# A change to a kernel

A Trainium2 kernel in raw Bass. Each change is traced through the code before it is run; then its result is given, and at the end why.

## The inputs

The reference program's inputs, by name, type and shape:

~~~text
x: float32 [1250, 1024]
src: int32 [20000]
dst: int32 [20000]
edge_type_8: int32 [20000]
L0_gnn_rms_w: float32 [1024]
L0_gnn_W_down: float32 [1024, 256]
L0_gnn_Wl: float32 [256, 256]
L0_gnn_Wr: float32 [256, 256]
L0_gnn_att: float32 [4, 64]
L0_gnn_W_up: float32 [256, 1024]
L1_gnn_W: float32 [1024, 1024]
L1_gnn_a: float32 [1, 2048]
L2_gnn_weight: float32 [8, 1024, 1024]
L2_gnn_root: float32 [1024, 1024]
L2_gnn_bias: float32 [1024]
L2_gnn_w_gate: float32 [2048, 1024]
L2_gnn_b_gate: float32 [1024]
L3_gnn_W: float32 [1024, 1024]
L3_gnn_b: float32 [1024]
~~~

## The kernel

This version passes the check below. Parts that the changes do not touch are left out, as marked.

~~~python
import concourse.bass as bass
from concourse import mybir
from contextlib import ExitStack
F32 = mybir.dt.float32
F32R = mybir.dt.float32r
F16 = mybir.dt.float16
I32 = mybir.dt.int32
ALU = mybir.AluOpType
ACT = mybir.ActivationFunctionType
AX = mybir.AxisListType
P = 128
N = 1250
D = 1024
E = 20000
NT = -(-N // P)
NP = NT * P
TAIL = N - (NT - 1) * P
KD = D // P
HALF = 512
R = 8
# ... lines 21 to 24 left out
SB = 32
NS = NP // SB
CA = EC + NT
CH2 = CA // 2
WG = -(-NS // 3)
LQ = -(-((E + NP + NS * (P - 1)) // P) // 4)
LS = 4 * LQ
CW = NP // 4
# ... lines 33 to 35 left out
AL = 320
PUTS_A1 = 72
BF16 = mybir.dt.bfloat16
QT = 4
QE = QT * P
# ... lines 41 to 46 stand in the diff
class Phase(ExitStack):
    def __init__(self, nc):
        super().__init__()
        self.nc, self.sems = nc, []
        self.callback(self.clear)
    def sem(self, name):
        self.sems.append(self.nc.alloc_semaphore(name))
        return self.sems[-1]
# ... lines 55 to 57 left out
class Count:
    def __init__(self, sem):
        self.sem, self.n = sem, 0
# ... lines 61 to 64 left out
class LayerNormRelu:
    def __init__(self, ctx, nc, tag, ps, deep=2, bufs=None):
        def sem(name):
            return ctx.sem(f"{tag}_{name}")
        def sb(name, shape, dt):
            return ctx.enter_context(nc.sbuf_tensor(f"{tag}_{name}", shape, dt))
        self.nc, self.ps, self.deep = nc, ps, deep
        self.h, self.hi, self.lo = bufs if bufs is not None else (
            sb("h", [P, 2, D], F32), sb("hi", [P, 2, KD, P], F32R), sb("lo", [P, 2, KD, P], F32R))
# ... lines 74 to 76 left out
        self.lo_ready = sem("lo_ready")
        self.used = sem("used")
        self.h_read = sem("h_read")
    def turn(self, pe, ident, b):
        pe.wait_ge(self.h_ready, b + 1)
        for half in range(2):
            if b >= self.deep:
                pe.wait_ge(self.lo_ready, 2 * (b - self.deep) + half + 1)
# ... lines 85 to 88 left out
    def part_hi(self, act, b):
        for half in range(2):
            act.wait_ge(self.turned, 2 * b + half + 1)
            if b >= 2 and half == 0:
                act.wait_ge(self.used, b - 1)
            self.nc.scalar.activation(self.hi[:, b % 2, 4 * half:4 * half + 4, :].rearrange("p k n -> p (k n)"),
                                      self.ps[2 * (b % self.deep) + half][:, :], ACT.Copy).then_inc(self.hi_ready, 1)
    def part_lo(self, dve, b):
        for half in range(2):
            dve.wait_ge(self.hi_ready, 2 * b + half + 1)
            self.nc.vector.tensor_tensor(self.lo[:, b % 2, 4 * half:4 * half + 4, :].rearrange("p k n -> p (k n)"),
                                         self.ps[2 * (b % self.deep) + half][:, :],
                                         self.hi[:, b % 2, 4 * half:4 * half + 4, :].rearrange("p k n -> p (k n)").bitcast(F32),
                                         ALU.subtract).then_inc(self.lo_ready, 1)
    def product(self, pe, b, w_hi, w_lo, banks, width=D, w_ready=None, between=None):
# ... lines 104 to 118 left out
class Norm:
    def __init__(self, nc, sb):
        self.nc = nc
        self.parts, self.mv = sb("parts", [P, NT, 2, 6]), sb("mv", [P, NT, 2])
        self.var, self.std = sb("var", [P, NT]), sb("std", [P, NT])
        self.rstd, self.shift = sb("rstd", [P, NT]), sb("shift", [P, NT])
    def begin(self, ctx, tag):
        self.s_var, self.s_std = ctx.sem(tag + "_var"), ctx.sem(tag + "_std")
        self.s_rstd, self.s_ready = ctx.sem(tag + "_rstd"), ctx.sem(tag + "_norm_ready")
# ... lines 128 to 138 left out
    def part_var(self, cols):
        self.nc.vector.tensor_scalar_add(self.var[:, cols], self.mv[:, cols, 1], LN_EPS).then_inc(self.s_var, 1)
    def part_vector(self, dve, cols, i):
        dve.wait_ge(self.s_std, i + 1)
        self.nc.vector.reciprocal(self.rstd[:, cols], self.std[:, cols]).then_inc(self.s_rstd, 1)
        dve.wait_ge(self.s_rstd, i + 1)
        self.nc.vector.scalar_tensor_tensor(out=self.shift[:, cols], in0=self.mv[:, cols, 0], scalar=-1.0, in1=self.rstd[:, cols],
                                            op0=ALU.mult, op1=ALU.mult).then_inc(self.s_ready, 1)
    def part_scalar(self, act, cols, i):
        act.wait_ge(self.s_var, i + 1)
        self.nc.scalar.activation(self.std[:, cols], self.var[:, cols], ACT.Sqrt).then_inc(self.s_std, 1)
    def scalar(self, act):
        act.wait_ge(self.s_var, 1)
        self.nc.scalar.activation(self.std[:, :], self.var[:, :], ACT.Sqrt).then_inc(self.s_std, 1)
        act.wait_ge(self.s_ready, 1)
def act_h(nc, act, ln, X, s, b):
    if b >= 2:
        act.wait_ge(ln.turned, 2 * (b - 2) + 2)
    nc.scalar.activation(ln.h[:, b % 2, :], X[:, b, :], ACT.Relu, bias=s.shift[:, b:b + 1],
                         scale=s.rstd[:, b:b + 1]).then_inc(ln.h_ready, 1)
class Weights:
    def __init__(self, ctx, nc, tag, dram, width=D, slots=4, stage=None):
        def sem(name):
            return ctx.sem(f"{tag}_{name}")
        self.nc, self.dram, self.slots = nc, dram, slots
        self.stage = ctx.enter_context(nc.sbuf_tensor(f"{tag}_stage", [P, slots, width], F32)) if stage is None else stage
        self.hi = ctx.enter_context(nc.sbuf_tensor(f"{tag}_hi", [P, KD, width], F32R))
        self.lo = ctx.enter_context(nc.sbuf_tensor(f"{tag}_lo", [P, KD, width], F32R))
        self.loaded = [sem(f"loaded{i}") for i in range(slots)]
        self.hi_out = sem("hi_out")
        self.lo_out = sem("lo_out")
    def load(self, sp, ks=range(KD)):
        for k in ks:
            if k >= self.slots:
                sp.wait_ge(self.lo_out, k - self.slots + 1)
            sp.dma_start(self.stage[:, k % self.slots, :], self.dram[k * P:(k + 1) * P, :]).then_inc(self.loaded[k % self.slots], 16)
    def part_hi(self, act, k):
        act.wait_ge(self.loaded[k % self.slots], 16 * (k // self.slots + 1))
        self.nc.scalar.activation(self.hi[:, k, :], self.stage[:, k % self.slots, :], ACT.Copy).then_inc(self.hi_out, 1)
    def part_lo(self, dve, k):
        dve.wait_ge(self.hi_out, k + 1)
        self.nc.vector.tensor_tensor(self.lo[:, k, :], self.stage[:, k % self.slots, :], self.hi[:, k, :].bitcast(F32),
                                     ALU.subtract).then_inc(self.lo_out, 1)
def row_broadcast(dram_row, width):
    return dram_row.rearrange("(a n) -> a n", a=1).to_broadcast([P, width])
def nodes_phase(nc, a, t, cst, X, ps, keep, st):
    with Phase(nc) as ctx:
        def sb(name, shape, dt=F32):
            return ctx.enter_context(nc.sbuf_tensor("e_" + name, shape, dt))
        def sem(name):
            return ctx.sem("e_" + name)
        ident, tri, along16 = cst["ident"], cst["tri"], cst["along16"]
        ln = LayerNormRelu(ctx, nc, "n0", ps, deep=1)
# ... lines 192 to 209 left out
        prod, acc = sb("prod", [P, 3 * CA]), sb("acc", [P, 3 * CA])
# ... lines 211 to 213 left out
        many, tiles, tiles16 = sb("many", [P, 1]), sb("tiles", [P, 1]), sb("tiles16", [P, 1], F16)
        base16, first = sb("base16", [P, NS], F16), sb("first", [P, 1])
# ... lines 216 to 220 left out
        RING = 6
# ... lines 222 to 233 left out
        s_w, s_edges, s_rms = sem("w_in"), sem("edges_in"), sem("rms_in")
# ... lines 235 to 240 left out
        s_tab = [sem(f"tab{i}") for i in range(XB)]
        s_chain = sem("v_chain")
# ... lines 243 to 247 left out
        s_spot, s_put, s_listed, s_ones = sem("spots_ready"), sem("puts_ready"), sem("listed"), sem("ones_set")
# ... lines 249 to 251 left out
        GROUPS = [range(g, min(g + 4, CA)) for g in range(0, CA, 4)]
# ... lines 253 to 371 left out
                nc.vector.tensor_scalar(keep["last"][:, :], ps[1][:, 65:65 + NS], -1.0, None, ALU.add)
# ... lines 373 to 629 left out
def softmax_phase(nc, a, t, cst, ps, keep):
    with Phase(nc) as ctx:
        def sb(name, shape, dt=F32):
            return ctx.enter_context(nc.sbuf_tensor("m_" + name, shape, dt))
        def sem(name):
            return ctx.sem("m_" + name)
# ... lines 636 to 638 left out
        NG, NX, NO, EARLY = 8, 4, 4, 16
# ... lines 640 to 653 left out
        s_chain = sem("v_chain")
# ... lines 655 to 710 left out
        def _(dve):
            chain = Count(s_chain)
# ... lines 713 to 722 left out
                nc.vector.tensor_tensor(oh[:, t0:t1, :], cst["along16"][:, 0:SB].unsqueeze(1).to_broadcast([P, t1 - t0, SB]),
                                        keep["dls16"][:, t0:t1].unsqueeze(2).to_broadcast([P, t1 - t0, SB]), ALU.is_equal).then_inc(s_oh, 1)
# ... lines 725 to 753 left out
            dve.wait_ge(s_eo, LQ)
            for c in range(HD):
                nc.vector.tensor_tensor_scan(hist[:, :, c], f[:, :], hist[:, :, c], 0.0, ALU.mult, ALU.add).then_inc(s_scan, 1)
            dve.wait_ge(s_scan, HD)
        @block.tensor
        def _(pe):
            def one_hots(n):
                pe.wait_ge(s_oh, 1 if 4 * n + 3 < EARLY else 2)
                if n >= 1:
                    pe.wait_ge(s_oht, n)
                for i in range(4):
                    last_ = nc.tensor.matmul(rep[i * SB:(i + 1) * SB, i * P:(i + 1) * P], oh[:, 4 * n + i, :], ident16[:, :], start=True, stop=True)
                last_.then_inc(s_rep, 1)
# ... lines 767 to 780 left out
            for i in range(LQ + 2):
# ... lines 782 to 803 left out
                if i < LQ:
                    pe.wait_ge(s_lg, i + 1)
                    if i >= 2:
                        pe.wait_ge(s_exp, i - 1)
# ... lines 808 to 814 stand in the diff
        def sem(name):
            return ctx.sem("u_" + name)
        ident, along16 = cst["ident"], cst["along16"]
        lsrc, bqs, dls, last, hist = keep["lsrc"], keep["bqs"], keep["dls"], keep["last"], keep["hist"]
        NR = 3
        tab = sb("tab", [P, NS, HD])
        den = sb("den", [P, NS])
        comb = sb("comb", [P, 2, H, P], F32R)
# ... lines 823 to 829 stand in the diff
        s_w, s_whi, s_wlo, s_tab, s_tab_g = sem("wu_in"), sem("wu_hi_out"), sem("wu_lo_out"), sem("tab_in"), sem("tab_in_g")
        s_norm, s_aT, s_hi, s_lo, s_up, s_xadd = sem("agg_normed"), sem("agg_turned"), sem("agg_hi"), sem("agg_lo"), sem("up_done"), sem("x_added")
        s_one, s_cmm, s_cout = sem("one_hots"), sem("counted"), sem("counts_copied")
        s_out = [sem(f"pairs_out{r}") for r in range(NR)]
# ... lines 834 to 854 stand in the diff
            for s in range(MINE, NS):
                n = nc.gpsimd.value_load(last[0:1, s:s + 1], min_val=0, max_val=LS - 1)
                pool.dma_start(tab[:, s, :], hist[:, bass.ds(n, 1), :].rearrange("p n d -> p (n d)")).then_inc(s_tab_g, 16)
        @block.scalar
# ... lines 859 to 865 stand in the diff
                    act.wait_ge(s_cmm, 4 * m + x + 1)
                    nc.scalar.activation(pairs[:, m % NR, x, :], ps[4 + x][:, 0:CW], ACT.Copy).then_inc(s_cout, 1)
                if m == FIRST - 4:
                    act.wait_ge(s_w, 32)
                    nc.scalar.activation(wu_hi[:, :, :], wu[:, :, :], ACT.Copy).then_inc(s_whi, 1)
                b = step_at(m)
                if 0 <= b < NT:
                    act.wait_ge(s_aT, b + 1)
# ... lines 874 to 879 stand in the diff
            def link(ins):
                chain.up(ins)
                dve.wait_ge(s_chain, chain.n)
            def one_hots(m):
                if m >= NR:
                    dve.wait_ge(s_cmm, 4 * (m - NR + 1))
# ... lines 886 to 893 stand in the diff
                    last_ = nc.vector.tensor_tensor(X[:, b, n * HALF:(n + 1) * HALF], X[:, b, n * HALF:(n + 1) * HALF], ps[2 + n][:, :], ALU.add)
                last_.then_inc(s_xadd, 1)
                dve.wait_ge(s_xadd, b + 1)
                st.tile(X, b, link)
            link(nc.vector.tensor_copy(srcf[:, :], lsrc[:, :]))
            link(nc.vector.tensor_scalar(quarter[:, :], srcf[:, :], float(CW), None, ALU.is_ge))
# ... lines 900 to 908 stand in the diff
                    nc.vector.tensor_copy(rowf[:, 0:1], row_i[:, :])
                    link(nc.vector.tensor_copy(lastf[:, :], last[:, :]))
                    link(nc.vector.tensor_scalar(rowf[:, 1:2], rowf[:, 0:1], float(LS // 2), None, ALU.add))
# ... lines 912 to 914 left out
                    nc.vector.tensor_copy(keep["sel"][:, :, 0], upto[:, :, 0])
                    link(nc.vector.tensor_tensor(keep["sel"][:, :, 1:NS], upto[:, :, 1:NS], upto[:, :, 0:NS - 1], ALU.subtract))
                if m == FIRST - 3:
                    dve.wait_ge(s_tab, 16 * MINE)
                    dve.wait_ge(s_tab_g, 16 * (NS - MINE))
                    link(nc.vector.tensor_scalar(den[:, :], tab[:, :, DH], 1e-16, None, ALU.add))
                    link(nc.vector.reciprocal(den[:, :], den[:, :]))
                    for g in range(NT // 2):
                        cut = slice(8 * g, 8 * g + 8)
                        nc.vector.tensor_tensor(tab[:, cut, 0:DH], tab[:, cut, 0:DH], den[:, cut].unsqueeze(2).to_broadcast([P, 8, DH]), ALU.mult).then_inc(s_norm, 1)
                    dve.wait_ge(s_whi, 1)
                    nc.vector.tensor_tensor(wu_lo[0:DH, :, :], wu[0:DH, :, :], wu_hi[0:DH, :, :].bitcast(F32), ALU.subtract).then_inc(s_wlo, 1)
                k = step_at(m)
                if 0 <= k - 1 < NT:
                    b = k - 1
                    dve.wait_ge(s_hi, b + 1)
                    nc.vector.tensor_tensor(comb[DH:P, b % 2, :, :].rearrange("p h (s d) -> p h s d", d=SB), ps[b % 2][DH:P, :].rearrange("p (s h d) -> p h s d", h=H, d=SB),
# ... lines 932 to 937 stand in the diff
                pe.wait_ge(s_norm, b // 2 + 1)
                if b >= 2:
                    pe.wait_ge(s_lo, b - 1)
# ... lines 941 to 944 left out
            def up(b):
                if b == 0:
                    pe.wait_ge(s_wlo, 1)
# ... lines 948 to 950 left out
                for h in range(H):
                    for n in range(2):
                        nc.tensor.matmul(ps[2 + n][:, :], comb[:, b % 2, h, :], wu_hi[:, h, n * HALF:(n + 1) * HALF], start=(h == 0), stop=False)
# ... lines 954 to 962 stand in the diff
                k = step_at(m)
                if 0 <= k < NT:
# ... lines 965 to 1125 stand in the diff
                                in_=keep["rec"][0:EP, c, :], in_offset=None).then_inc(done, 16)
    pool.wait_ge(done, 16 * len(columns))
def neighbour_phase(nc, a, t, cst, X, ps, st, h1, al, ar, dinv, keep):
    with Phase(nc) as ctx:
        def sb(name, shape, dt=F32):
            return ctx.enter_context(nc.sbuf_tensor("q_" + name, shape, dt))
        def sem(name):
            return ctx.sem("q_" + name)
# ... lines 1134 to 1149 left out
        s_off, s_whole, s_deg, s_root = sem("self_off"), sem("counts_copied"), sem("deg_done"), sem("deg_root")
        s_row, s_rowout = sem("al_turned"), sem("al_row_out")
        s_chain, s_u, s_ex, s_pr = sem("v_chain"), sem("u_ready"), sem("ex_ready"), sem("p_ready")
        s_phi, s_plo, s_hhi, s_hlo = sem("p_hi_out"), sem("p_lo_out"), sem("h1_hi_out"), sem("h1_lo_out")
        s_agg, s_neg, s_en, s_x, s_out = sem("agg_done"), sem("neg_ready"), sem("exp_ready"), sem("x_ready"), sem("x_out")
        s_bank, s_listed = sem("banks_read"), sem("listed")
        block = ctx.enter_context(nc.Block())
        @block.sync
        def _(sp):
            def counts_in(b):
                cols = t["counts"].rearrange("(k p) n -> p k n", p=P)[:, :, b * P:(b + 1) * P]
                sp.dma_start(p[:, b % CB, :, :], cols).then_inc(s_p[b % CB], 16)
            for b in range(CB):
                counts_in(b)
            for b in range(NT):
# ... lines 1165 to 1167 left out
                if b >= 2:
                    sp.wait_ge(s_x, b - 1)
                    sp.dma_start(t["x2"][(b - 2) * P:(b - 1) * P, :], X[:, b - 2, :]).then_inc(s_out, 16)
            for b in range(NT - 2, NT):
                sp.wait_ge(s_x, b + 1)
                sp.dma_start(t["x2"][b * P:(b + 1) * P, :], X[:, b, :]).then_inc(s_out, 16)
            sp.wait_ge(s_out, 16 * NT)
# ... lines 1175 to 1217 left out
        def _(dve):
            chain = Count(s_chain)
# ... lines 1220 to 1316 left out
def relations_phase(nc, a, t, cst, X, ps, st, keep):
    with Phase(nc) as ctx:
        def sb(name, shape, dt=F32):
            return ctx.enter_context(nc.sbuf_tensor("r_" + name, shape, dt))
        def sem(name):
            return ctx.sem("r_" + name)
        ident, along, bq = cst["ident"], cst["along"], keep["bq"]
# ... lines 1324 to 1327 left out
        WS, YB, GB, CB, HB = 4, 3, 2 * QT, 2, 6
        weight, root, gate = a["L2_gnn_weight"], a["L2_gnn_root"], a["L2_gnn_w_gate"]
# ... lines 1330 to 1334 left out
        FIRST = [R * NT + 3, 2 * R * NT + 3]
# ... lines 1336 to 1339 left out
        stage = sb("stage", [P, WS, HALF])
        w_hi, w_lo = sb("w_hi", [P, KD, HALF], F32R), sb("w_lo", [P, KD, HALF], F32R)
# ... lines 1342 to 1353 left out
        s_w, s_whi, s_wlo, s_wfree = [sem(f"w_in{i}") for i in range(WS)], sem("w_hi_out"), sem("w_lo_out"), sem("w_used")
        s_prod, s_yev, s_dev, s_yout = sem("products"), sem("y_copied"), sem("u_or_z_read"), [sem(f"y_out{i}") for i in range(YB)]
        s_meta, s_split, s_bias, s_u0 = sem("list_in"), sem("list_split"), sem("gate_bias_in"), sem("bias_in")
        s_chain = sem("v_chain")
        s_oh, s_cmm, s_cadd = sem("one_hots"), sem("counted"), sem("counts_added")
# ... lines 1359 to 1435 left out
            def w_part(n):
                act.wait_ge(s_w[n % WS], 16 * (n // WS + 1))
                if n >= KD:
                    act.wait_ge(s_wfree, n - KD + 1)
                nc.scalar.activation(w_hi[:, n % KD, :], stage[:, n % WS, :], ACT.Copy).then_inc(s_whi, 1)
# ... lines 1441 to 1494 left out
            def w_part(n):
                dve.wait_ge(s_whi, n + 1)
                nc.vector.tensor_tensor(w_lo[:, n % KD, :], stage[:, n % WS, :], w_hi[:, n % KD, :].bitcast(F32), ALU.subtract).then_inc(s_wlo, 1)
            def one_hots(i, u):
                cols = slice(i * QT, (i + 1) * QT)
                nc.vector.tensor_tensor(oht[:, u, :].rearrange("p (t r) -> p t r", r=R), along[:, 0:R].unsqueeze(1).to_broadcast([P, QT, R]),
                                        meta[:, cols, 2].unsqueeze(2).to_broadcast([P, QT, R]), ALU.is_equal)
                return nc.vector.tensor_tensor(oh[:, u, :].rearrange("p (t d) -> p t d", d=P), along[:, :].unsqueeze(1).to_broadcast([P, QT, P]),
                                               dl[:, cols].unsqueeze(2).to_broadcast([P, QT, P]), ALU.is_equal)
            def count(i):
                if i >= CB:
                    dve.wait_ge(s_cmm, i - CB + 1)
                one_hots(i, i % CB).then_inc(s_oh, 1)
# ... lines 1508 to 1671 left out
def tail_phase(nc, a, t, cst, X, x_at, ps, st, dinv, out):
    with Phase(nc) as ctx:
        def sb(name, shape, dt=F32):
            return ctx.enter_context(nc.sbuf_tensor("z_" + name, shape, dt))
        def at_next():
            return -(-nc.sbuf_base // 32) * 32
        def placed(name, shape, dt, offset):
            return nc.alloc_sbuf_tensor_at("z_" + name, shape, dt, offset=offset)
        def sem(name):
            return ctx.sem("z_" + name)
        ident = cst["ident"]
        st.begin(ctx, "l3s")
        stage = sb("stage", [P, 4, D])
        wa_hi, wa_lo = sb("wa_hi", [P, KD, HALF], F32R), sb("wa_lo", [P, KD, HALF], F32R)
        h = sb("h", [P, 2, D])
        hi, lo = sb("hi", [P, 2, KD, P], F32R), sb("lo", [P, 2, KD, P], F32R)
# ... lines 1688 to 1697 left out
        ln = LayerNormRelu(ctx, nc, "l3", ps, bufs=(h, hi, lo))
        arrived = [sem("in0"), sem("in1")]
        s_turn, s_hi, s_lo, s_mm, s_th, s_z, s_x, s_out = (sem(n) for n in (
            "turned", "hi_out", "lo_out", "product_done", "tanh_ready", "z_ready", "x_ready", "x3_out"))
        s_in, s_wturn, s_whi, s_wlo, s_bias = [sem(f"w_in{o}") for o in range(KD)], sem("w_turned"), sem("w_hi_out"), sem("w_lo_out"), sem("bias_in")
# ... lines 1703 to 1705 left out
        s_chain = sem("v_chain")
        EARLY, LATE = slice(0, 8), slice(8, NT)
# ... lines 1708 to 1770 left out
            def w_part(g):
                act.wait_ge(s_wturn, g + 1)
                nc.scalar.activation(group(g)[2], w_bank(g)[:, :].rearrange("p (k n) -> p k n", n=P), ACT.Copy).then_inc(s_whi, 1)
# ... lines 1774 to 1825 left out
            def w_part(g):
                dve.wait_ge(s_whi, g + 1)
                nc.vector.tensor_tensor(group(g)[3], w_bank(g)[:, :].rearrange("p (k n) -> p k n", n=P), group(g)[2].bitcast(F32), ALU.subtract).then_inc(s_wlo, 1)
# ... lines 1829 to 1914 left out
        def _(pe):
# ... lines 1916 to 1976 left out
            for b in range(1, NT):
# ... lines 1978 to 1981 left out
                for k in range(KD):
                    if k % 4 == 0:
                        pe.wait_ge(ln.lo_ready, 2 * b + k // 4 + 1)
                    half_step(b, k, 0)
                    last = half_step(b, k, 1)
                last.then_inc(ln.used, 1)
# ... lines 1988 to 1999 left out
def constants(nc, cst, t):
    with Phase(nc) as ctx:
# ... lines 2002 to 2010 left out
        def _(pool):
            nc.gpsimd.iota(pads[:, :, :], pattern=[[0, LT], [0, REC]], base=0, channel_multiplier=R).then_inc(s_pads, 1)
            nc.gpsimd.memset(cst["ident"][:, :], 0.0).then_inc(s_set, 1)
# ... lines 2014 to 2016 left out
            nc.gpsimd.memset(cst["tri"][:, :], 1.0).then_inc(s_set, 1)
# ... lines 2018 to 2025 left out
        def _(dve):
# ... lines 2027 to 2030 left out
            nc.vector.tensor_copy(cst["along"][:, :], along_i[:, :])
def gnn_kernel(nc, a, out, stop=None):
    t = {"xl": nc.dram_tensor("t_xl", [NP, XL], F32, kind="Internal").ap(),
# ... lines 2034 to 2039 stand in the diff
         "tiles": nc.dram_tensor("t_tiles", [LS, P * CW], F16, kind="Internal").ap()}
    for n in ("x2", "x3", "h2", "zx"):
        t[n] = nc.dram_tensor("t_" + n, [NP, D], F32, kind="Internal").ap()
    with Phase(nc) as ctx:
        def sb(name, shape, dt=F32):
            return ctx.enter_context(nc.sbuf_tensor(name, shape, dt))
        ps = [ctx.enter_context(nc.psum_tensor(f"bank{i}", [P, HALF], F32)) for i in range(8)]
        cst = {"ident": sb("ident", [P, P]), "tri": sb("tri", [P, CA], F16), "ident16": sb("ident16", [P, P], F16), "along": sb("along", [P, P]),
               "ones": sb("ones", [P, 2]), "ones16": sb("ones16", [P, 2], F16)}
        x_at = -(-nc.sbuf_base // 32) * 32
        X = sb("x", [P, NT, D])
        al, ar, dinv = sb("al", [P, NT]), sb("ar", [P, NT]), sb("dinv", [P, NT])
        constants(nc, cst, t)
        st = Norm(nc, sb)
# ... lines 2054 to 2059 stand in the diff
                keep["lsrc"], keep["bqs"] = listed("lsrc", [P, LS], I32), listed("bqs", [P, LS], I32)
                keep["rst"], keep["dls"], keep["att"] = listed("rst", [P, LS]), listed("dls", [P, LS]), listed("att", [P, HID])
                cst["unit"], cst["along16"] = listed("unit", [P, CA], F16), listed("along16", [P, AL], F16)
                keep["dls16"] = listed("dls16", [P, LS], F16)
                keep["oh"], keep["last"] = listed("oh", [P, LS, SB], F16), listed("last", [P, NS], I32)
# ... lines 2065 to 2073 stand in the diff
_INS = ["x", "src", "dst", "edge_type_8", "L0_gnn_rms_w", "L0_gnn_W_down", "L0_gnn_Wl", "L0_gnn_Wr", "L0_gnn_att", "L0_gnn_W_up",
        "L1_gnn_W", "L1_gnn_a", "L2_gnn_weight", "L2_gnn_root", "L2_gnn_bias", "L2_gnn_w_gate", "L2_gnn_b_gate", "L3_gnn_W", "L3_gnn_b"]
def kernel(**inputs):
    import numpy as _np
# ... lines 2078 to 2090 left out
~~~

## The check

Each version is built for the chip and then run in the instruction-level simulator with its race detector on. The run must end, and the outputs must be finite and agree with the reference within bounds. A version can fail by a data race, a semaphore race, a deadlock, NaN or inf, wrong values, a read of memory that it has not written, or a refusal by the build. The simulator fills memory that was never written with NaN and refuses most reads of bytes that still belong to an earlier tile.

## Change 1, to the kernel above

~~~diff
--- before.py
+++ after.py
@@ -41,6 +41,8 @@
 NQ = (E + NT * (QE - 1)) // QE
 LT = NQ * QT
 CC = EC // 2
+PRE = 5
+M1 = 30
 REC = 3
 XB = 4
 LN_EPS = 1e-5
@@ -808,7 +810,7 @@
                     for x in range(4):
                         last_ = nc.tensor.transpose(vb[i % 2][:, x * P:(x + 1) * P], spread[:, i % 2, x, :, :].rearrange("p h d -> p (h d)"), ident[:, :])
                     last_.then_inc(s_v, 1)
-def up_phase(nc, a, t, cst, X, ps, keep, st):
+def up_phase(nc, a, t, cst, X, ps, keep, st, stage_at):
     with Phase(nc) as ctx:
         def sb(name, shape, dt=F32):
             return ctx.enter_context(nc.sbuf_tensor("u_" + name, shape, dt))
@@ -823,7 +825,7 @@
         wu, wu_hi, wu_lo = sb("wu", [P, H, D]), sb("wu_hi", [P, H, D], F32R), sb("wu_lo", [P, H, D], F32R)
         srcf, part = sb("srcf", [P, LS]), sb("part", [P, LS])
         quarter = sb("quarter", [P, LS])
-        col16, row16 = sb("col16", [P, LS], F16), sb("row16", [P, LS], F16)
+        col, row16 = sb("col", [P, LS]), sb("row16", [P, LS], F16)
         one_r, one_c = sb("one_r", [P, NR, 4, P], F16), sb("one_c", [P, NR, 4, CW], F16)
         pairs = sb("pairs", [P, NR, 4, CW], F16)
         lastf, row_i, rowf, upto = sb("lastf", [P, NS]), sb("row_i", [P, 1], I32), sb("rowf", [P, 2]), sb("upto", [P, 2, NS])
@@ -834,21 +836,36 @@
         s_chain, s_iota = sem("v_chain"), sem("iota")
         block = ctx.enter_context(nc.Block())
         FIRST = 16
-        STEPS = [FIRST + 11 * k // 4 for k in range(NT + 3)]
+        STEPS = [FIRST + k for k in range(NT + 3)]
         MINE = 12
-        assert STEPS[-1] < LQ
+        EARLY = slice(0, 8)
+        assert STEPS[-1] < M1
+        stage = keep["stage"] = nc.alloc_sbuf_tensor_at("stage", [P, PRE, D], F32, offset=stage_at)
+        st.begin(ctx, "us")
+        s_cols, s_kept, s_stage = sem("columns_ready"), sem("lists_out"), sem("w_in")
         def step_at(m):
             return STEPS.index(m) if m in STEPS else -1
         @block.sync
         def _(sp):
-            for m in range(LQ):
+            sp.wait_ge(s_cols, 1)
+            sp.dma_start(t["cols"], col[:, :]).then_inc(s_kept, 16)
+            sp.dma_start(t["rows"], row16[:, :]).then_inc(s_kept, 16)
+            sp.dma_start(t["along"], along16[:, :]).then_inc(s_kept, 16)
+            for m in range(M1):
                 if m < MINE:
                     n = nc.sync.value_load(last[0:1, m:m + 1], min_val=0, max_val=LS - 1)
                     sp.dma_start(tab[:, m, :], hist[:, bass.ds(n, 1), :].rearrange("p n d -> p (n d)")).then_inc(s_tab, 16)
                 sp.wait_ge(s_cout, 4 * m + 4)
                 sp.dma_start(t["tiles"][4 * m:4 * m + 4, :].rearrange("x (p c) -> p x c", c=CW), pairs[:, m % NR, :, :]).then_inc(s_out[m % NR], 16)
+                if m == FIRST:
+                    sp.wait_ge(s_tab, 16 * MINE)
+                    sp.wait_ge(s_tab_g, 16 * (NS - MINE))
+                    for k in range(PRE):
+                        sp.dma_start(stage[:, k, :], a["L1_gnn_W"][k * P:(k + 1) * P, :]).then_inc(s_stage, 16)
             for r in range(NR):
-                sp.wait_ge(s_out[r], 16 * len(range(r, LQ, NR)))
+                sp.wait_ge(s_out[r], 16 * len(range(r, M1, NR)))
+            sp.wait_ge(s_kept, 48)
+            sp.wait_ge(s_stage, 16 * PRE)
         @block.gpsimd
         def _(pool):
             nc.gpsimd.iota(row_i[:, :], pattern=[[1, 1]], base=0, channel_multiplier=1).then_inc(s_iota, 1)
@@ -859,7 +876,7 @@
         def _(act):
             for x in range(2):
                 act.dma_start(wu[x * DH:(x + 1) * DH, :, :], a["L0_gnn_W_up"].rearrange("(h j) n -> j h n", j=DH)).then_inc(s_w, 16)
-            for m in range(LQ):
+            for m in range(M1):
                 if m >= NR:
                     act.wait_ge(s_out[m % NR], 16 * (m // NR))
                 for x in range(4):
@@ -874,6 +891,7 @@
                     if b >= 2:
                         act.wait_ge(s_up, b - 1)
                     nc.scalar.activation(comb[:, b % 2, :, :].rearrange("p h (s d) -> p h s d", d=SB), ps[b % 2][:, :].rearrange("p (s h d) -> p h s d", h=H, d=SB), ACT.Copy).then_inc(s_hi, 1)
+            st.part_scalar(act, EARLY, 0)
         @block.vector
         def _(dve):
             chain = Count(s_chain)
@@ -886,8 +904,8 @@
                 cut = slice(4 * m, 4 * m + 4)
                 nc.vector.tensor_tensor(one_r[:, m % NR, :, :], along16[:, 0:P].unsqueeze(1).to_broadcast([P, 4, P]),
                                         row16[:, cut].unsqueeze(2).to_broadcast([P, 4, P]), ALU.is_equal)
-                nc.vector.tensor_tensor(one_c[:, m % NR, :, :], along16[:, 0:CW].unsqueeze(1).to_broadcast([P, 4, CW]),
-                                        col16[:, cut].unsqueeze(2).to_broadcast([P, 4, CW]), ALU.is_equal).then_inc(s_one, 1)
+                for x in range(4):
+                    nc.vector.tensor_scalar(one_c[:, m % NR, x, :], along16[:, 0:CW], col[:, 4 * m + x:4 * m + x + 1], None, ALU.is_equal).then_inc(s_one, 1)
             def up_add(b):
                 dve.wait_ge(s_up, b + 1)
                 for n in range(2):
@@ -900,9 +918,10 @@
             for q in range(2, 4):
                 link(nc.vector.tensor_scalar(part[:, :], srcf[:, :], float(q * CW), None, ALU.is_ge))
                 link(nc.vector.tensor_tensor(quarter[:, :], quarter[:, :], part[:, :], ALU.add))
-            nc.vector.scalar_tensor_tensor(out=col16[:, :], in0=quarter[:, :], scalar=-float(CW), in1=srcf[:, :], op0=ALU.mult, op1=ALU.add)
+            nc.vector.scalar_tensor_tensor(out=col[:, :], in0=quarter[:, :], scalar=-float(CW), in1=srcf[:, :], op0=ALU.mult, op1=ALU.add)
             link(nc.vector.scalar_tensor_tensor(out=row16[:, :], in0=quarter[:, :], scalar=float(SB), in1=dls[:, :], op0=ALU.mult, op1=ALU.add))
-            for m in range(LQ):
+            nc.vector.sem_inc(s_cols, 1)
+            for m in range(M1):
                 one_hots(m)
                 if m == 2:
                     dve.wait_ge(s_iota, 1)
@@ -932,6 +951,9 @@
                                             comb[DH:P, b % 2, :, :].rearrange("p h (s d) -> p h s d", d=SB).bitcast(F32), ALU.subtract).then_inc(s_lo, 1)
                 if 0 <= k - 3 < NT:
                     up_add(k - 3)
+                if k - 3 == EARLY.stop - 1:
+                    st.part_var(EARLY)
+            st.part_vector(dve, EARLY, 0)
         @block.tensor
         def _(pe):
             def turn(b):
@@ -954,9 +976,9 @@
                     for n in range(2):
                         last_ = nc.tensor.matmul(ps[2 + n][:, :], comb[0:DH, b % 2, h, :], wu_lo[0:DH, h, n * HALF:(n + 1) * HALF], start=False, stop=(h == H - 1))
                 last_.then_inc(s_up, 1)
-            for m in range(LQ):
-                pe.wait_ge(s_one, m + 1)
+            for m in range(M1):
                 for x in range(4):
+                    pe.wait_ge(s_one, 4 * m + x + 1)
                     if m >= 1:
                         pe.wait_ge(s_cout, 4 * (m - 1) + x + 1)
                     nc.tensor.matmul(ps[4 + x][:, 0:CW], one_r[:, m % NR, x, :], one_c[:, m % NR, x, :], start=True, stop=True).then_inc(s_cmm, 1)
@@ -965,161 +987,215 @@
                     turn(k)
                 if 0 <= k - 2 < NT:
                     up(k - 2)
-def product_phase(nc, a, t, cst, X, ps, st, tag, weight, finish, keep, new_norm=True):
+def attention_phase(nc, a, t, cst, X, ps, st, h1, al, ar, keep, stage_at):
     with Phase(nc) as ctx:
-        ln = LayerNormRelu(ctx, nc, tag, ps, deep=1)
-        if new_norm:
-            st.begin(ctx, tag + "s")
-        w = Weights(ctx, nc, tag + "w", weight, slots=2)
-        done = ctx.sem(tag + "_read")
-        f = finish(ctx, ln, done)
+        def sb(name, shape, dt=F32):
+            return ctx.enter_context(nc.sbuf_tensor("a_" + name, shape, dt))
+        def sem(name):
+            return ctx.sem("a_" + name)
+        def placed(name, shape, dt, offset):
+            return nc.alloc_sbuf_tensor_at("a_" + name, shape, dt, offset=stage_at + offset)
+        a_row = a["L1_gnn_a"].rearrange("a n -> (a n)")
+        assert -(-nc.sbuf_base // 32) * 32 == stage_at
+        sb("room", [P, PRE, D])
+        stage = keep["stage"]
+        NR = 3
+        one_r, one_c = placed("one_r", [P, NR, 4, P], F16, 0), placed("one_c", [P, NR, 4, CW], F16, NR * 8 * P)
+        pairs = placed("pairs", [P, NR, 4, CW], F16, NR * 8 * (P + CW))
+        HN, WIDE = LS // 2, 2 * CW
+        c_in, c_out = placed("c_in", [P, 3, 2, WIDE], F16, 0), placed("c_out", [P, 2, WIDE], F32, 12 * WIDE)
+        ln = LayerNormRelu(ctx, nc, "a1", ps, deep=1)
+        st.begin(ctx, "a1s")
+        w_hi, w_lo = sb("w_hi", [P, KD, D], F32R), sb("w_lo", [P, KD, D], F32R)
+        vec, prod = sb("vec", [P, 2 * D]), sb("prod", [P, D])
+        col, row16, along16 = sb("col", [P, LS]), sb("row16", [P, LS], F16), sb("along16", [P, AL], F16)
+        s_w, s_whi, s_wlo = [sem(f"w_in{k}") for k in range(PRE, KD)], sem("w_hi_out"), sem("w_lo_out")
+        s_vec, s_chain, s_listed, done = sem("vec_in"), sem("v_chain"), sem("listed"), sem("read")
+        s_lists, s_one, s_cmm, s_cout = sem("lists_in"), sem("one_hots"), sem("counted"), sem("counts_copied")
+        s_out = [sem(f"pairs_out{r}") for r in range(NR)]
+        s_cin = [sem(f"tiles_in{r}") for r in range(3)]
+        s_sum, s_cev, s_sumout = sem("tiles_summed"), sem("sums_copied"), [sem(f"counts_out{r}") for r in range(2)]
+        LATE = slice(8, NT)
         sel = keep["sel"]
-        CHUNKS, HN, WIDE = P // 2, LS // 2, 2 * CW
-        CUTS = [(0, CW), (CW, CW)]
-        GROUPS = [(c, j) for c in range(CHUNKS) for j in range(len(CUTS))]
-        c_in = ctx.enter_context(nc.sbuf_tensor(tag + "_c_in", [P, 3, 2, WIDE], F16))
-        c_out = ctx.enter_context(nc.sbuf_tensor(tag + "_c_out", [P, 2, WIDE], F32))
-        s_cin = [ctx.sem(f"{tag}_tiles_in{r}") for r in range(3)]
-        s_sum, s_cev, s_cout = ctx.sem(tag + "_tiles_summed"), ctx.sem(tag + "_sums_copied"), [ctx.sem(f"{tag}_counts_out{r}") for r in range(2)]
+        COUNTS = [(m, x) for m in range(M1, LQ) for x in range(4)]
+        CHUNKS = P // 2
+        SUMS = [(c, j) for c in range(CHUNKS) for j in range(2)]
+        GAPS, AHEAD = 3 * KD, 6
+        C_END, S_AT, S_END = 4 * GAPS + 12, 4 * GAPS + 18, (NT - 1) * GAPS - 3
+        def spread_over(n, first, end):
+            at = {}
+            for i in range(n):
+                at.setdefault(first + i * (end - first) // n, []).append(i)
+            return at
+        counts_at, sums_at = spread_over(len(COUNTS), 0, C_END), spread_over(len(SUMS), S_AT, S_END)
+        def within(at, b):
+            return [i for g in range((b - 1) * GAPS, b * GAPS) for i in at.get(g, [])] if b >= 1 else []
+        def quads_for(b):
+            first = {COUNTS[i][0]: g for g in counts_at for i in counts_at[g] if COUNTS[i][1] == 0}
+            return [m for m in range(M1, LQ) if (b - 1) * GAPS + AHEAD <= first[m] < b * GAPS + AHEAD]
         block = ctx.enter_context(nc.Block())
-        def groups_of(b):
-            return range(len(GROUPS) * (b - 1) // (NT - 1), len(GROUPS) * b // (NT - 1)) if b >= 1 else range(0)
         @block.sync
         def _(sp):
-            f.sync(sp)
-            w.load(sp)
+            sp.dma_start(col[:, :], t["cols"]).then_inc(s_lists, 16)
+            sp.dma_start(row16[:, :], t["rows"]).then_inc(s_lists, 16)
+            sp.dma_start(along16[:, :], t["along"]).then_inc(s_lists, 16)
+            for k in range(PRE, KD):
+                sp.wait_ge(s_wlo, k - PRE + 1)
+                sp.dma_start(stage[:, k - PRE, :], a["L1_gnn_W"][k * P:(k + 1) * P, :]).then_inc(s_w[k - PRE], 16)
+            sp.dma_start(vec[:, :], row_broadcast(a_row, 2 * D)).then_inc(s_vec, 16)
+            for i in range(LQ - M1):
+                sp.wait_ge(s_cout, 4 * i + 4)
+                sp.dma_start(t["tiles"][4 * (M1 + i):4 * (M1 + i) + 4, :].rearrange("x (p c) -> p x c", c=CW), pairs[:, i % NR, :, :]).then_inc(s_out[i % NR], 16)
+            for r in range(NR):
+                sp.wait_ge(s_out[r], 16 * len(range(r, LQ - M1, NR)))
+            sp.wait_ge(s_cmm, len(COUNTS))
             for c in range(CHUNKS + 2):
                 if c < CHUNKS:
                     if c >= 3:
-                        sp.wait_ge(s_sum, len(CUTS) * (c - 2))
+                        sp.wait_ge(s_sum, 2 * (c - 2))
                     for x in range(2):
                         sp.dma_start(c_in[0:HN, c % 3, x, :], t["tiles"][x * HN:(x + 1) * HN, c * WIDE:(c + 1) * WIDE]).then_inc(s_cin[c % 3], 16)
                 if c >= 2:
                     e = c - 2
                     q, d0 = e // 16, 2 * (e % 16)
-                    sp.wait_ge(s_cev, len(CUTS) * (e + 1))
+                    sp.wait_ge(s_cev, 2 * (e + 1))
                     sp.dma_start(t["counts"].rearrange("(s d) n -> s d n", d=SB)[:, d0:d0 + 2, q * CW:(q + 1) * CW],
-                                 c_out[0:NS, e % 2, :].rearrange("s (d n) -> s d n", d=2)).then_inc(s_cout[e % 2], 16)
+                                 c_out[0:NS, e % 2, :].rearrange("s (d n) -> s d n", d=2)).then_inc(s_sumout[e % 2], 16)
             for r in range(2):
-                sp.wait_ge(s_cout[r], 16 * (CHUNKS // 2))
+                sp.wait_ge(s_sumout[r], 16 * (CHUNKS // 2))
         @block.gpsimd
         def _(pool):
-            f.gpsimd(pool)
+            list_puts(nc, pool, t, keep, s_listed, range(PUTS_A1))
         @block.scalar
         def _(act):
-            if new_norm:
-                st.scalar(act)
-            f.before_h(act, 0)
+            def w_part(k):
+                if k >= PRE:
+                    act.wait_ge(s_w[k - PRE], 16)
+                nc.scalar.activation(w_hi[:, k, :], stage[:, k % PRE, :], ACT.Copy).then_inc(s_whi, 1)
+            def count_out(i):
+                m, x = COUNTS[i]
+                q = m - M1
+                act.wait_ge(s_cmm, i + 1)
+                if i == 0:
+                    act.wait_ge(s_wlo, KD)
+                if q >= NR and x == 0:
+                    act.wait_ge(s_out[q % NR], 16 * (q // NR))
+                nc.scalar.activation(pairs[:, q % NR, x, :], ps[2 + i % 2][:, 0:CW], ACT.Copy).then_inc(s_cout, 1)
+            def sum_out(g):
+                c, j = SUMS[g]
+                act.wait_ge(s_sum, g + 1)
+                if c >= 2 and j == 0:
+                    act.wait_ge(s_sumout[c % 2], 16 * (c // 2))
+                nc.scalar.activation(c_out[0:NS, c % 2, j * CW:(j + 1) * CW], ps[2 + g % 2][0:NS, 0:CW], ACT.Copy).then_inc(s_cev, 1)
             act_h(nc, act, ln, X, st, 0)
-            for b in range(NT + 1):
+            w_part(0)
+            ln.part_hi(act, 0)
+            for k in range(1, 3):
+                w_part(k)
+            act_h(nc, act, ln, X, st, 1)
+            for k in range(3, KD):
+                w_part(k)
+            for b in range(1, NT + 1):
+                if b + 1 == LATE.start:
+                    st.part_scalar(act, LATE, 0)
+                    act.wait_ge(st.s_ready, 1)
                 if b + 1 < NT:
-                    f.before_h(act, b + 1)
                     act_h(nc, act, ln, X, st, b + 1)
                 if b < NT:
-                    if b == 0:
-                        for k in range(KD):
-                            w.part_hi(act, k)
-                            if k == 1:
-                                ln.part_hi(act, b)
-                    else:
-                        ln.part_hi(act, b)
-                for g in groups_of(b - 1):
-                    c, j = GROUPS[g]
-                    c0, n = CUTS[j]
-                    act.wait_ge(s_sum, g + 1)
-                    if c >= 2 and j == 0:
-                        act.wait_ge(s_cout[c % 2], 16 * (c // 2))
-                    nc.scalar.activation(c_out[0:NS, c % 2, c0:c0 + n], ps[2 + g % 2][0:NS, 0:n], ACT.Copy).then_inc(s_cev, 1)
-                if b >= 1:
-                    f.scalar(act, b - 1)
+                    ln.part_hi(act, b)
+                for i in within(counts_at, b - 1):
+                    count_out(i)
+                for g in within(sums_at, b - 1):
+                    sum_out(g)
+                act.wait_ge(ln.used, b)
+                for n in range(2):
+                    last = nc.scalar.activation(h1[:, b - 1, n * HALF:(n + 1) * HALF], ps[4 + 2 * ((b - 1) % 2) + n][:, :], ACT.Copy)
+                last.then_inc(done, 1)
         @block.vector
         def _(dve):
-            if new_norm:
-                st.vector(dve)
-            for b in range(NT + 1):
+            def w_part(k):
+                dve.wait_ge(s_whi, k + 1)
+                nc.vector.tensor_tensor(w_lo[:, k, :], stage[:, k % PRE, :], w_hi[:, k, :].bitcast(F32), ALU.subtract).then_inc(s_wlo, 1)
+            def one_hots(m):
+                q = m - M1
+                if q == 0:
+                    dve.wait_ge(s_wlo, KD)
+                    dve.wait_ge(s_lists, 48)
+                if q >= NR:
+                    dve.wait_ge(s_cmm, 4 * (q - NR + 1))
+                nc.vector.tensor_tensor(one_r[:, q % NR, :, :], along16[:, 0:P].unsqueeze(1).to_broadcast([P, 4, P]),
+                                        row16[:, 4 * m:4 * m + 4].unsqueeze(2).to_broadcast([P, 4, P]), ALU.is_equal)
+                for x in range(4):
+                    nc.vector.tensor_scalar(one_c[:, q % NR, x, :], along16[:, 0:CW], col[:, 4 * m + x:4 * m + x + 1], None, ALU.is_equal).then_inc(s_one, 1)
+            def ends(b):
                 if b == 0:
-                    for k in range(KD):
-                        w.part_lo(dve, k)
-                        if k == 1:
-                            ln.part_lo(dve, b)
-                elif b < NT:
+                    dve.wait_ge(s_vec, 16)
+                dve.wait_ge(done, b + 1)
+                for j, out in enumerate((al, ar)):
+                    if 2 * b + j > 0:
+                        dve.wait_ge(s_chain, 2 * b + j)
+                    nc.vector.tensor_tensor_reduce(out=prod[:, :], in0=h1[:, b, :], in1=vec[:, j * D:(j + 1) * D], scale=1.0, scalar=0.0,
+                                                   op0=ALU.mult, op1=ALU.add, accum_out=out[:, b:b + 1]).then_inc(s_chain, 1)
+            st.part_var(LATE)
+            w_part(0)
+            ln.part_lo(dve, 0)
+            for k in range(1, KD):
+                w_part(k)
+            for m in quads_for(0):
+                one_hots(m)
+            for b in range(1, NT + 1):
+                if b == 7:
+                    st.part_vector(dve, LATE, 0)
+                if b < NT:
                     ln.part_lo(dve, b)
-                if b >= 1:
-                    f.vector(dve, b - 1)
-            f.vector_end(dve)
+                for m in quads_for(b):
+                    one_hots(m)
+                ends(b - 1)
+            dve.wait_ge(s_chain, 2 * NT)
         @block.tensor
         def _(pe):
+            def count(i):
+                m, x = COUNTS[i]
+                pe.wait_ge(s_one, i + 1)
+                if i >= 2:
+                    pe.wait_ge(s_cout, i - 1)
+                nc.tensor.matmul(ps[2 + i % 2][:, 0:CW], one_r[:, (m - M1) % NR, x, :], one_c[:, (m - M1) % NR, x, :], start=True, stop=True).then_inc(s_cmm, 1)
             def sum_of_tiles(g):
-                c, j = GROUPS[g]
-                c0, n = CUTS[j]
+                c, j = SUMS[g]
+                if g < 2:
+                    pe.wait_ge(s_cout, len(COUNTS) - 1 + g)
                 if j == 0:
                     pe.wait_ge(s_cin[c % 3], 32 * (c // 3 + 1))
                 if g >= 2:
                     pe.wait_ge(s_cev, g - 1)
                 for x in range(2):
-                    last = nc.tensor.matmul(ps[2 + g % 2][0:NS, 0:n], sel[0:HN, x, :], c_in[0:HN, c % 3, x, c0:c0 + n], start=(x == 0), stop=(x == 1))
+                    last = nc.tensor.matmul(ps[2 + g % 2][0:NS, 0:CW], sel[0:HN, x, :], c_in[0:HN, c % 3, x, j * CW:(j + 1) * CW], start=(x == 0), stop=(x == 1))
                 last.then_inc(s_sum, 1)
-            def sums(b, k):
-                todo = groups_of(b)
-                for g in todo[len(todo) * max(k - 1, 0) // 6:len(todo) * max(k, 0) // 6]:
-                    sum_of_tiles(g)
             ln.turn(pe, cst["ident"][:, :], 0)
             for b in range(NT):
                 if b + 1 < NT:
                     ln.turn(pe, cst["ident"][:, :], b + 1)
                 if b >= 2:
                     pe.wait_ge(done, b - 1)
-                ln.product(pe, b, w.hi, w.lo, [ps[4 + 2 * (b % 2)], ps[5 + 2 * (b % 2)]], w_ready=w.lo_out, between=sums)
-class Finish:
-    def __init__(self, nc, ctx, ln, done, ps, X):
-        self.nc, self.ln, self.done, self.ps, self.X = nc, ln, done, ps, X
-        self.make(ctx)
-    def make(self, ctx):
-        pass
-    def bank(self, b, n):
-        return self.ps[4 + 2 * (b % 2) + n]
-    def sync(self, sp):
-        pass
-    def gpsimd(self, pool):
-        pass
-    def before_h(self, act, b):
-        pass
-    def scalar(self, act, b):
-        pass
-    def vector(self, dve, b):
-        pass
-    def vector_end(self, dve):
-        pass
-def attention_phase(nc, a, t, cst, X, ps, st, h1, al, ar, keep):
-    a_row = a["L1_gnn_a"].rearrange("a n -> (a n)")
-    class F(Finish):
-        def make(self, ctx):
-            def sem(name):
-                return ctx.sem("a_" + name)
-            self.vec = ctx.enter_context(nc.sbuf_tensor("a_vec", [P, 2 * D], F32))
-            self.prod = ctx.enter_context(nc.sbuf_tensor("a_prod", [P, D], F32))
-            self.vec_in, self.chain, self.listed = sem("vec_in"), sem("v_chain"), sem("listed")
-        def gpsimd(self, pool):
-            list_puts(nc, pool, t, keep, self.listed, range(PUTS_A1))
-        def sync(self, sp):
-            sp.dma_start(self.vec[:, :], row_broadcast(a_row, 2 * D)).then_inc(self.vec_in, 16)
-        def scalar(self, act, b):
-            act.wait_ge(self.ln.used, b + 1)
-            for n in range(2):
-                last = nc.scalar.activation(h1[:, b, n * HALF:(n + 1) * HALF], self.bank(b, n)[:, :], ACT.Copy)
-            last.then_inc(self.done, 1)
-        def vector(self, dve, b):
-            if b == 0:
-                dve.wait_ge(self.vec_in, 16)
-            dve.wait_ge(self.done, b + 1)
-            for j, out in enumerate((al, ar)):
-                if 2 * b + j > 0:
-                    dve.wait_ge(self.chain, 2 * b + j)
-                nc.vector.tensor_tensor_reduce(out=self.prod[:, :], in0=h1[:, b, :], in1=self.vec[:, j * D:(j + 1) * D], scale=1.0, scalar=0.0,
-                                               op0=ALU.mult, op1=ALU.add, accum_out=out[:, b:b + 1]).then_inc(self.chain, 1)
-        def vector_end(self, dve):
-            dve.wait_ge(self.chain, 2 * NT)
-    product_phase(nc, a, t, cst, X, ps, st, "a1", a["L1_gnn_W"], lambda ctx, ln, done: F(nc, ctx, ln, done, ps, X), keep)
+                for k in range(KD):
+                    if k % 4 == 0:
+                        pe.wait_ge(ln.lo_ready, 2 * b + k // 4 + 1)
+                    if b == 0:
+                        pe.wait_ge(s_wlo, k + 1)
+                    for j, (x_, w_, first, end) in enumerate(((ln.hi, w_hi, k == 0, False), (ln.hi, w_lo, False, False), (ln.lo, w_hi, False, k == KD - 1))):
+                        for n in range(2):
+                            last = nc.tensor.matmul(ps[4 + 2 * (b % 2) + n][:, :], x_[:, b % 2, k, :], w_[:, k, n * HALF:(n + 1) * HALF], start=first, stop=end)
+                        if b >= 1 and not end:
+                            for i in counts_at.get((b - 1) * GAPS + 3 * k + j, []):
+                                count(i)
+                            for g in sums_at.get((b - 1) * GAPS + 3 * k + j, []):
+                                sum_of_tiles(g)
+                last.then_inc(ln.used, 1)
+                if b >= 1:
+                    for i in counts_at.get(b * GAPS - 1, []):
+                        count(i)
+                    for g in sums_at.get(b * GAPS - 1, []):
+                        sum_of_tiles(g)
 def list_puts(nc, pool, t, keep, done, columns):
     for c in columns:
         pool.indirect_dma_start(out=t["list"][:, :], out_offset=bass.IndirectOffsetOnAxis(ap=keep["cell"][0:EP, c:c + 1], axis=0),
@@ -2034,6 +2110,9 @@
          "xr": nc.dram_tensor("t_xr", [NP, 2 * HID], F32, kind="Internal").ap(),
          "list": nc.dram_tensor("t_list", [LT * P, REC], I32, kind="Internal").ap(),
          "inv": nc.dram_tensor("t_inv", [NP * R, 1], F32, kind="Internal").ap(),
+         "cols": nc.dram_tensor("t_cols", [P, LS], F32, kind="Internal").ap(),
+         "rows": nc.dram_tensor("t_rows", [P, LS], F16, kind="Internal").ap(),
+         "along": nc.dram_tensor("t_along", [P, AL], F16, kind="Internal").ap(),
          "y0": nc.dram_tensor("t_y0", [NP * R, HALF], F32, kind="Internal").ap(),
          "y1": nc.dram_tensor("t_y1", [NP * R, HALF], F32, kind="Internal").ap(),
          "counts": nc.dram_tensor("t_counts", [NP, NP], F32, kind="Internal").ap(),
@@ -2054,6 +2133,7 @@
         keep = {"bq": sb("bq", [P, NQ], I32), "sel": sb("sel", [P, 2, NS], F16)}
         with nc.sbuf_tensor("rec", [P, EC, REC], I32) as rec, nc.sbuf_tensor("cell", [P, EC], I32) as cell:
             keep["rec"], keep["cell"] = rec, cell
+            stage_at = -(-nc.sbuf_base // 32) * 32 + 4 * NT * D
             with ExitStack() as lists:
                 def listed(name, shape, dt=F32):
                     return lists.enter_context(nc.sbuf_tensor(name, shape, dt))
@@ -2065,9 +2145,9 @@
                 nodes_phase(nc, a, t, cst, X, ps, keep, st)
                 keep["hist"] = listed("hist", [P, LS, HD])
                 softmax_phase(nc, a, t, cst, ps, keep)
-                up_phase(nc, a, t, cst, X, ps, keep, st)
+                up_phase(nc, a, t, cst, X, ps, keep, st, stage_at)
             with nc.sbuf_tensor("h1", [P, NT, D], F32) as h1:
-                attention_phase(nc, a, t, cst, X, ps, st, h1, al, ar, keep)
+                attention_phase(nc, a, t, cst, X, ps, st, h1, al, ar, keep, stage_at)
             neighbour_phase(nc, a, t, cst, X, ps, st, h1, al, ar, dinv, keep)
         relations_phase(nc, a, t, cst, X, ps, st, keep)
         tail_phase(nc, a, t, cst, X, x_at, ps, st, dinv, out)
~~~

### Trace

1. Diff in order.
   - Constants PRE=5, M1=30.
   - up_phase: `col` becomes F32. STEPS get stride 1. `stage` is placed at stage_at. New semaphores are s_cols, s_kept, s_stage and the "us" norm set. The loops shrink to M1. One-hots become four `tensor_scalar`, with s_one at 4 per m. EARLY norms are added.
   - product_phase and Finish are removed. attention_phase is rewritten with stage slots, counts for quads 30..51, sums in banks 2 and 3, and LATE norms.
   - DRAM gains cols, rows and along. gnn_kernel gains stage_at.

2. Sizes: NT=10, NP=1280, NS=40, CW=320, LQ=ceil(205/4)=52, LS=208. STEPS run 16..28, so `assert STEPS[-1] < M1` holds (28<30).

3. `col` and `row16` leave by DMA. Is `col` complete at `nc.vector.sem_inc(s_cols, 1)`? The `col` write carries no increment, but the next instruction, `row16`, is linked, and DVE waits on s_chain before sem_inc. The Trainium skill's PSUM page calls the VectorE queue strict FIFO. It also warns that a sequencer increment is no completion signal, and here the chain wait stands before it. SP does not start before s_cols, and DVE needs nothing of SP before it. Closed.

4. One-hots: PE waits `s_one, 4 * m + x + 1`. For m=0 the values are 1..4; for m=29 they are 117..120. `one_r` is written ahead of the first increment. Slot reuse still waits s_cmm 4(m-2). The F32 pointer scalar is [P,1] beside an F16 stream, which is legal. The values lie within 0..319.

5. Stride-1 steps. At step k PE runs turn(k) and up(k-2), and DVE runs lo(k-1) and up_add(k-3). Act hi(k) waits s_up k-1, given by up(k-2) in the same PE step. That needs at most DVE step k, which needs act step k-1 and PE step k-1. Every edge goes backwards, so the printed lines hold no cycle. The waits at 941 to 950 are partly left out. Last: k=12 gives up_add(9). `k - 3 == 7` is met at k=10, after the linked st.tile(7).

6. Does `stage` land on live bytes? It covers 40960..61440 relative to the list base. The lists before hist come to about 19.2 KB, taking HID=H*DH=256. With HD=65, hist runs to about 73.3 KB, so stage lies inside hist. Its readers are the tab loads. SP at m=16 waits `s_tab` 192 and `s_tab_g` 448 before loading stage, so the hist reads have landed. SP ends with s_stage 80, s_kept 48 and each s_out. Closed.

7. Placement in attention. h1 takes 40960, so the assert on the base equals round32(base)+40960. Bytes, rounded to 32 and with EC=160: constants 1696, X 40960, al/ar/dinv 192, Norm 832, bq and sel 384, rec and cell 2560, giving 46624. h1 gives 87584, room 108064, ln (24576) 132640, w (65536) 198176, vec and prod 210464, lists 1888, total 212352. The skill's SBUF size is 224-16 KiB=212992. It fits by a few hundred bytes, if the base begins at 0 and EC is not larger. In up_phase only 416 bytes are added, at roughly 206 KB.

8. Stage slots: k=5 overwrites slot 0 after s_wlo 1, and k=7 overwrites slot 2 after s_wlo 3. DVE lo(k) follows act hi(k), so both readers are done. Each reload has its own semaphore.

9. Overlays. one_r is 0..3072, one_c ..10752, pairs ..18432, within 20480. DVE writes after s_wlo 8, and act writes pairs after s_wlo 8. c_in is 0..7680 and c_out 7680..12800. SP first waits all of s_out (pairs read) and s_cmm 88 (one-hots read). c_out follows c_in through s_cin and s_sum. Closed.

10. Counts: 88 of them over gaps 0..107. Quads start at 0,4,9,14,19,24,29,...,103. quads_for(0) gives q0 and q1, with no ring wait. quads_for(1) gives q2..q6, and q6 waits s_cmm 16, which PE reaches in its b=1 once q2 and q3 exist. PE count 2 waits s_cout 1, which act gives in its b=2. Act gets there after part_hi(2), which needs turn(2) (start of PE b=1) and used 1. Both are met. q21 falls to DVE b=5 and waits s_cmm 76, reached in PE b=4. No cycle.

11. Gap 24b-1: the loop omits j=2,k=7 because `end` is true, and the trailing `b * GAPS - 1` covers it. Act iteration b drains the gaps of PE b-1 before waiting used b. The increment of used precedes that last gap, and nothing reverses it.

12. Sums: gaps 114..212. Sum 0 waits s_cout 87 (bank 2, count 86) and sum 1 waits 88 (bank 3). Later sums wait s_cev g-1. SP load c waits s_sum 2(c-2), the store waits s_cev, and c_out reuse waits s_sumout. The last sum, 127 at gap 212, is in PE b=9 and is drained by act b=10. Turns use banks 0 and 1, products 4..7. No bank is shared without a wait.

13. LATE norm: act b=7 gives s_std then waits s_ready. DVE b=7 runs part_vector first, having needed only done 6, from act b=6. Tile 8 needs column 8 at exactly that act_h. EARLY columns come from up_phase.

14. EARLY `s_ready` is incremented by DVE's last instruction in up_phase and no wait meets it before Phase clears. Is the clear ordered? The clear (55 to 57) is left out, and the Block's end is not printed. The passing `constants` also ends in an unsignalled DVE write, `cst["along"]`, which suggests a draining end but does not prove one. The softmax scan's own final wait shows care taken elsewhere. This stays a residual risk.

15. Weighing: no certain fault appears. The riskiest new access is the stage DMA over hist, closed by the s_tab and s_tab_g waits. The tight space and the unwaited s_ready remain as smaller doubts. The forecast is a pass.

Verdict before the run: it passes the check (chance of passing: 73 in 100).

### Result

The version passed the check. It also gave the right result on a Trainium2 chip.

## Why change 1 passed

A near version read memory that it had not written, or went out of bounds:

~~~text
RuntimeError: Attempt to read data for sbuf tensor a_stage (id: 139) accessed memory that's potentially conflicting with
  - u_stage_10837 (line 843, 
~~~

From that version to this one:

~~~diff
--- before.py
+++ after.py
@@ -841,5 +841,5 @@
         EARLY = slice(0, 8)
         assert STEPS[-1] < M1
-        stage = nc.alloc_sbuf_tensor_at("u_stage", [P, PRE, D], F32, offset=stage_at)
+        stage = keep["stage"] = nc.alloc_sbuf_tensor_at("stage", [P, PRE, D], F32, offset=stage_at)
         st.begin(ctx, "us")
         s_cols, s_kept, s_stage = sem("columns_ready"), sem("lists_out"), sem("w_in")
@@ -998,5 +998,6 @@
         a_row = a["L1_gnn_a"].rearrange("a n -> (a n)")
         assert -(-nc.sbuf_base // 32) * 32 == stage_at
-        stage = sb("stage", [P, PRE, D])
+        sb("room", [P, PRE, D])
+        stage = keep["stage"]
         NR = 3
         one_r, one_c = placed("one_r", [P, NR, 4, P], F16, 0), placed("one_c", [P, NR, 4, CW], F16, NR * 8 * P)
@@ -1020,5 +1021,5 @@
         CHUNKS = P // 2
         SUMS = [(c, j) for c in range(CHUNKS) for j in range(2)]
-        GAPS = 3 * KD
+        GAPS, AHEAD = 3 * KD, 6
         C_END, S_AT, S_END = 4 * GAPS + 12, 4 * GAPS + 18, (NT - 1) * GAPS - 3
         def spread_over(n, first, end):
@@ -1032,5 +1033,5 @@
         def quads_for(b):
             first = {COUNTS[i][0]: g for g in counts_at for i in counts_at[g] if COUNTS[i][1] == 0}
-            return [m for m in range(M1, LQ) if (b - 1) * GAPS + GAPS // 2 <= first[m] < b * GAPS + GAPS // 2]
+            return [m for m in range(M1, LQ) if (b - 1) * GAPS + AHEAD <= first[m] < b * GAPS + AHEAD]
         block = ctx.enter_context(nc.Block())
         @block.sync
~~~

The most fragile point is the handover of five weight tiles between phases. `up_phase` fills `stage` by DMA and `attention_phase` reads it in `w_part`, with no load of slots 0 to 4 before the first read. It holds because `stage = keep["stage"] = nc.alloc_sbuf_tensor_at("stage", [P, PRE, D], F32, offset=stage_at)` makes one tensor, and attention reads that same tensor through `stage = keep["stage"]`. `sb("room", [P, PRE, D])` only reserves the bytes, and the assert on `nc.sbuf_base` pins the reservation to `stage_at`.

The near version used two tensors: `u_stage` placed at `stage_at`, and a new `stage = sb("stage", [P, PRE, D])` in attention. Its message names that pair: a read of `a_stage` conflicts with `u_stage`. The rule comes from the check's text and the message: most reads of bytes that still belong to an earlier tile are refused when they go through another tensor. By the assert the address was the same, so the near version likely held the right bytes on a chip (not run). The `AHEAD` edit in the same difference moves when one-hots are built.

The load itself is ordered. SP waits `s_tab` 192 and `s_tab_g` 448 before it overwrites `hist`, and `s_stage` 80 before the block ends.

The trace in hindsight. Steps 6, 8 and 9 carried the forecast: the load over `hist`, the reuse of stage slots and the overlays all recount correctly. The trace missed the risk that the near version met. It never asked under which tensor attention reads the five preloaded tiles, though its step 7 used the assert on their address.

Step 10 is false in "over gaps 0..107": count 87 sits at 87*108//88 = 106, so the gaps used end at 106. Its quad sets and waits stand.

Step 7 took EC=160, step 6 took HID and HD, step 4 took the source range, and step 5 the waits of `up`, all from left-out lines. Step 14 rested on the left-out clear. The result settles that the space fits and that the checker accepts the unwaited `s_ready`.

To carry over. When a phase preloads SBUF for a later phase, check that the later phase reads through the same tensor object, and that other tensors stay off those bytes until they are read, here by a separate reservation at the same address.
